# A change to a kernel

A Trainium2 kernel in Tile. Each change is traced through the code before it is run; then its result is given, and at the end why.

## The inputs

From the reference program:

~~~python
kernel_name = 'mk_xattn_ffn_d2_seqx_r8_df4a0a'
~~~

The reference program's inputs, by name, type and shape:

~~~text
x: float32 [64, 64, 128]
ctx_768: float32 [64, 64, 96]
mask_BxS_bf1: bool [64, 64]
mask_BxS2_bf1: bool [64, 64]
L0_xattn_Wq: float32 [128, 128]
L0_xattn_Wk: float32 [96, 128]
L0_xattn_Wv: float32 [96, 128]
L0_xattn_W_film_in: float32 [128, 256]
L0_xattn_b_film_in: float32 [256]
L0_xattn_W_film_out: float32 [128, 256]
L0_xattn_b_film_out: float32 [256]
L0_xattn_g_norm_in: float32 [128]
L0_xattn_b_norm_in: float32 [128]
L0_xattn_g_norm_out: float32 [128]
L0_xattn_b_norm_out: float32 [128]
L0_xattn_g_ffn: float32 [128]
L0_xattn_b_ffn: float32 [128]
L0_xattn_W1: float32 [128, 512]
L0_xattn_b1: float32 [512]
L0_xattn_W2: float32 [512, 128]
L0_xattn_b2: float32 [128]
L0_xattn_log_dt: float32 [128]
L0_xattn_A_re: float32 [128, 64]
L0_xattn_A_im: float32 [128, 64]
L0_xattn_C_re: float32 [128, 64]
L0_xattn_C_im: float32 [128, 64]
L0_xattn_D_skip: float32 [128]
L0_xattn_mod_gate: float32 []
L0_ffn_rw1: float32 [128, 512]
L0_ffn_rb1: float32 [512]
L0_ffn_rw2: float32 [512, 8]
L0_ffn_rb2: float32 [8]
L0_ffn_ew1: float32 [8, 128, 512]
L0_ffn_eb1: float32 [8, 512]
L0_ffn_ew2: float32 [8, 512, 128]
L0_ffn_eb2: float32 [8, 128]
L1_xattn_Wq: float32 [128, 128]
L1_xattn_bq: float32 [128]
L1_xattn_Wk: float32 [96, 128]
L1_xattn_bk: float32 [128]
L1_xattn_Wv: float32 [96, 128]
L1_xattn_bv: float32 [128]
L1_xattn_Wo: float32 [128, 128]
L1_xattn_bo: float32 [128]
L1_xattn_scale: float32 [1]
L1_ffn_Wg: float32 [8, 128]
L1_ffn_W1: float32 [8, 256, 128]
L1_ffn_b1: float32 [8, 256]
L1_ffn_A1: float32 [8, 16, 128]
L1_ffn_B1: float32 [8, 256, 16]
L1_ffn_W2: float32 [8, 128, 256]
L1_ffn_b2: float32 [8, 128]
L1_ffn_A2: float32 [8, 16, 256]
L1_ffn_B2: float32 [8, 128, 16]
L1_ffn_W3: float32 [8, 256, 128]
L1_ffn_b3: float32 [8, 256]
L1_ffn_A3: float32 [8, 16, 128]
L1_ffn_B3: float32 [8, 256, 16]
~~~

## The kernel

This version passes the check below.

~~~python
import math
from contextlib import ExitStack
import numpy as np
import concourse.bass as bass
import concourse.tile as tile
from concourse import mybir
from concourse._compat import with_exitstack
from concourse.masks import make_identity
F32 = mybir.dt.float32
I32 = mybir.dt.int32
U32 = mybir.dt.uint32
U8 = mybir.dt.uint8
AF = mybir.ActivationFunctionType
ALU = mybir.AluOpType
AX = mybir.AxisListType
PSUM = bass.MemoryType.PSUM
DRAM = bass.MemoryType.DRAM
P = 128
NT = 32
NG = 8
GT = 4
EPS = 1e-5
TAKEN = -3.0e38
MASKED = -1.0e30
E8 = 8
CAP = 512
NSLOT = E8 * CAP
PV = {}
_at = 0
for _n, _w in (
    ("log_dt", 1), ("D_skip", 1), ("g_ffn", 1), ("b_ffn", 1), ("b1", 4), ("rb1", 4),
    ("bq", 1), ("bk", 1), ("bv", 1), ("eb1", 32), ("lb1", 16), ("lb3", 16),
    ("A_re", 64), ("A_im", 64), ("C_re", 64), ("C_im", 64),
):
    PV[_n] = (_at, _w)
    _at += _w
NPV = _at
RV = {}
_at = 0
for _n, _w in (
    ("g_in", 128), ("b_in", 128), ("g_out", 128), ("b_out", 128), ("b2", 128), ("bo", 128),
    ("eb2", 1024), ("bf_in", 256), ("bf_out", 256), ("rb2", 8), ("mod_gate", 1), ("scale", 1),
):
    RV[_n] = (_at, _w)
    _at += _w
NRV = _at
def bc(ap, axis, n):
    a = ap.unsqueeze(axis)
    shape = list(a.shape)
    shape[axis] = n
    return a.to_broadcast(shape)
def pipelined(stages, beside=()):
    todo, live, beside = list(stages), [], list(beside)
    end = object()
    while todo or live:
        if todo:
            live.append(todo.pop(0))
        live = [s for s in live if next(s, end) is not end]
        beside = [s for s in beside if next(s, end) is not end]
    for s in beside:
        for _ in s:
            pass
@with_exitstack
def fused_kernel(ctx: ExitStack, tc: tile.TileContext, d, out):
    nc = tc.nc
    V, A, G, T = nc.vector, nc.scalar, nc.gpsimd, nc.tensor
    cst = ctx.enter_context(tc.tile_pool(name="cst", bufs=1))
    wk = ctx.enter_context(tc.tile_pool(name="wk", bufs=2))
    sm = ctx.enter_context(tc.tile_pool(name="sm", bufs=3))
    pst = ctx.enter_context(tc.tile_pool(name="pst", bufs=2, space=PSUM))
    psm = ctx.enter_context(tc.tile_pool(name="psm", bufs=4, space=PSUM))
    pss = ctx.enter_context(tc.tile_pool(name="pss", bufs=2, space=PSUM))
    dram = ctx.enter_context(tc.tile_pool(name="dram", bufs=1, space=DRAM))
    def pt():
        return pst.tile([P, 512], F32, tag="t", name="pt")
    def pm():
        return psm.tile([P, 512], F32, tag="m", name="pm")
    def ps():
        return pss.tile([P, 512], F32, tag="s", name="ps")
    def w4(tag, **kw):
        return wk.tile([P, GT, P], F32, tag=tag, name=tag, **kw)
    x_v = d["x"].rearrange("(n p) c -> p n c", p=P)
    ctx_v = d["ctx"].rearrange("(n p) c -> p n c", p=P)
    out_v = out.rearrange("(n p) c -> p n c", p=P)
    X = []
    for g in range(NG):
        X.append(cst.tile([P, GT, P], F32, tag=f"X{g}", name=f"X{g}"))
    ctxT = [cst.tile([96, 512], F32, tag=f"ctxT{g}", name=f"ctxT{g}") for g in range(NG)]
    nc.sync.dma_start(X[0], x_v[:, 0:GT, :])
    pv = cst.tile([P, NPV], F32, name="pv")
    nc.sync.dma_start(pv, d["pv"])
    rv = cst.tile([P, NRV], F32, name="rv")
    nc.scalar.dma_start(rv, d["rv"].to_broadcast([P, NRV]))
    def col(name, i=0):
        a, _ = PV[name]
        return pv[:, a + i : a + i + 1]
    def cols(name):
        a, w = PV[name]
        return pv[:, a : a + w]
    def row(name):
        a, w = RV[name]
        return rv[:, a : a + w]
    def load(name, shape, src, eng=nc.sync):
        t = cst.tile(shape, F32, tag=name, name=name)
        eng.dma_start(t, src)
        return t
    Wq0 = load("Wq0", [P, P], d["Wq0"])
    Wk0 = load("Wk0", [96, P], d["Wk0"])
    Wv0 = load("Wv0", [96, P], d["Wv0"])
    WF = load("WF", [P, 512], d["WF"])
    vm8 = cst.tile([P, NT, 64], U8, name="vm8")
    for b2 in range(2):
        nc.scalar.dma_start(
            vm8[64 * b2 : 64 * b2 + 64],
            bc(d["vmask"].rearrange("(n two) g -> two n g", two=2)[b2], 0, 64),
        )
    tm8 = cst.tile([P, NT], U8, name="tm8")
    nc.scalar.dma_start(tm8, d["tmask"])
    W1 = load("W1", [P, 512], d["W1"])
    W2 = load("W2", [P, 4, P], d["W2"].rearrange("(c p) e -> p c e", p=P))
    rw1 = load("rw1", [P, 512], d["rw1"])
    rw2 = load("rw2", [P, 4, E8], d["rw2"].rearrange("p (c e) -> p c e", e=E8))
    Wq1 = load("Wq1", [P, P], d["Wq1"])
    Wk1 = load("Wk1", [96, P], d["Wk1"])
    Wv1 = load("Wv1", [96, P], d["Wv1"])
    Wo1 = load("Wo1", [P, P], d["Wo1"])
    WgT = load("WgT", [P, E8], d["WgT"])
    lb2 = load("lb2", [E8, P], d["lb2"])
    ident = cst.tile([P, P], F32, name="ident")
    make_identity(nc, ident)
    ones = cst.tile([P, P], F32, name="ones")
    G.memset(ones, 1.0)
    mhalf = cst.tile([P, GT], F32, name="mhalf")
    G.memset(mhalf, -0.5)
    tri = cst.tile([P, P], F32, name="tri")
    G.affine_select(
        out=tri, in_=ones, compare_op=ALU.is_gt, fill=0.0, base=0, pattern=[[1, P]], channel_multiplier=-1
    )
    I2 = cst.tile([P, 64], F32, name="I2")
    V.tensor_tensor(I2, ident[:, 0:64], ident[:, 64:128], ALU.add)
    def block_mask(name, width, n):
        m = cst.tile([P, n], F32, tag=name, name=name)
        G.affine_select(
            out=m, in_=ones[:, 0:n], compare_op=ALU.is_ge, fill=0.0, base=0,
            pattern=[[-width, n]], channel_multiplier=1,
        )
        G.affine_select(
            out=m, in_=m, compare_op=ALU.is_ge, fill=0.0, base=width - 1,
            pattern=[[width, n]], channel_multiplier=-1,
        )
        return m
    m32 = block_mask("m32", 32, 4)
    m64 = block_mask("m64", 64, 2)
    m8 = block_mask("m8", 8, 16)
    mh = cst.tile([P, 4], F32, name="mh")
    V.tensor_reduce(mh, m8.rearrange("p (r h) -> p h r", h=4), AX.X, ALU.add)
    iota8 = cst.tile([P, E8], F32, name="iota8")
    G.iota(iota8, pattern=[[1, E8]], base=0, channel_multiplier=0, allow_small_or_imprecise_dtypes=True)
    tm4 = cst.tile([P, NT], F32, name="tm4")
    V.tensor_copy(tm4, tm8)
    V.tensor_scalar(tm4, tm4, 0.25, None, ALU.mult)
    mg = row("mod_gate")
    V.tensor_scalar(WF, WF, mg, None, ALU.mult)
    fb = cst.tile([P, 512], F32, name="fb")
    V.tensor_scalar(fb[:, 0:256], row("bf_in"), mg, None, ALU.mult)
    V.tensor_scalar(fb[:, 256:512], row("bf_out"), mg, None, ALU.mult)
    V.tensor_scalar(fb[:, 0:128], fb[:, 0:128], 1.0, None, ALU.add)
    V.tensor_scalar(fb[:, 256:384], fb[:, 256:384], 1.0, None, ALU.add)
    disp = dram.tile([NSLOT, P], F32, name="disp")
    eo_d = dram.tile([NSLOT, P], F32, name="eo_d")
    zero = cst.tile([P, 512], F32, name="zero")
    G.memset(zero, 0.0)
    nc.sync.dma_start(
        disp.rearrange("(p a b) c -> p a (b c)", p=P, b=4), bc(zero, 1, NSLOT // P // 4)
    )
    def ln_stats(src, keep=None):
        st = sm.tile([P, GT, 6], F32, tag="st", name="st")
        for j in range(GT):
            V.bn_stats(st[:, j, :], src[:, j, :])
        mv = keep if keep is not None else sm.tile([P, GT, 2], F32, tag="mv", name="mv")
        for j in range(GT):
            V.bn_aggr(mv[:, j, :], st[:, j, :])
        ve = sm.tile([P, GT], F32, tag="ve", name="ve")
        G.tensor_scalar(ve, mv[:, :, 1], EPS, None, ALU.add)
        G.tensor_tensor(mv[:, :, 1], ve, mhalf, ALU.pow)
        return mv
    def ln_apply(dst, src, mv):
        for j in range(GT):
            V.tensor_scalar(dst[:, j, :], src[:, j, :], mv[:, j, 0:1], mv[:, j, 1:2], ALU.subtract, ALU.mult)
    def to_features(src):
        t = pt()
        for j in range(GT):
            T.transpose(t[:, j * P : (j + 1) * P], src[:, j, :], ident)
        return t
    l0 = ExitStack()
    big = l0.enter_context(tc.tile_pool(name="big", bufs=1))
    stat = [big.tile([P, GT, 2], F32, tag=f"stat{g}", name=f"stat{g}") for g in range(NG)]
    cT = [big.tile([P, 512], F32, tag=f"cT{g}", name=f"cT{g}") for g in range(NG)]
    XC = [big.tile([P, P, 16], F32, tag=f"XC{h}", name=f"XC{h}") for h in range(2)]
    BT = big.tile([P, P, 64], F32, name="BT")
    def s4d_kernel():
        bt, x1 = BT.rearrange("p d l -> p (d l)"), XC[1].rearrange("p d n -> p (d n)")
        place = {}
        def s(tag, n=64, parts=P):
            at = place.setdefault(tag, sum(-(-w // 64) * 64 for w in width.values()))
            width[tag] = n
            assert at + n <= 2048
            return x1[0:parts, at : at + n]
        width = {}
        def tt(o, a, b, op, eng=G):
            eng.tensor_tensor(o, a, b, op)
            return o
        Are, Aim, Cre, Cim = (cols(n) for n in ("A_re", "A_im", "C_re", "C_im"))
        ebase = s("ebase")
        G.memset(ebase, math.e)
        fix = 1.0 - math.log(float(np.float32(math.e)))
        def exp_to(o, x, n):
            t = s("exc", n)
            G.tensor_tensor(o, ebase[:, 0:n], x, ALU.pow)
            G.tensor_scalar(t, x, fix, 1.0, ALU.mult, ALU.add)
            G.tensor_tensor(o, o, t, ALU.mult)
        dt = s("dt", 1)
        exp_to(dt, col("log_dt"), 1)
        are, th = s("are"), s("th")
        V.tensor_scalar(are, Are, dt, None, ALU.mult)
        V.tensor_scalar(th, Aim, dt, None, ALU.mult)
        er = s("er")
        exp_to(er, are, 64)
        k = s("k")
        V.tensor_scalar(k, th, 1.0 / (2 * math.pi), 12582912.0, ALU.mult, ALU.add)
        V.tensor_scalar(k, k, -12582912.0, None, ALU.add)
        c1 = 6.28125
        c2 = 0.00193500518798828125
        c3 = 2 * math.pi - c1 - c2
        for c in (c1, c2, c3):
            V.scalar_tensor_tensor(th, k, -c, th, ALU.mult, ALU.add)
        V.tensor_scalar(th, th, math.pi, -math.pi, ALU.min, ALU.max)
        sn, sh = s("sn"), s("sh")
        A.activation(sn, th, AF.Sin)
        A.activation(sh, th, AF.Sin, scale=0.5)
        cs = s("cs")
        tt(cs, sh, sh, ALU.mult)
        V.tensor_scalar(cs, cs, -2.0, 1.0, ALU.mult, ALU.add)
        zr, zi = s("zr0"), s("zi0")
        tt(zr, er, cs, ALU.mult)
        tt(zi, er, sn, ALU.mult)
        z1 = s("z1")
        V.tensor_scalar(z1, zr, -1.0, None, ALU.add)
        ta, tb = s("ta"), s("tb")
        nr, ni = s("nr"), s("ni")
        tt(ta, Cre, z1, ALU.mult)
        tt(tb, Cim, zi, ALU.mult)
        tt(nr, ta, tb, ALU.subtract)
        ta, tb = s("ta"), s("tb")
        tt(ta, Cre, zi, ALU.mult)
        tt(tb, Cim, z1, ALU.mult)
        tt(ni, ta, tb, ALU.add)
        q = s("q")
        ta, tb = s("ta"), s("tb")
        tt(ta, Are, Are, ALU.mult)
        tt(tb, Aim, Aim, ALU.mult)
        tt(q, ta, tb, ALU.add)
        V.reciprocal(q, q)
        V.tensor_scalar(q, q, 2.0, None, ALU.mult)
        yield
        Wr = bt[:, 0:4096].rearrange("p (l n) -> p l n", n=64)
        Wi = bt[:, 4096:6144].rearrange("p (l n) -> p l n", n=64)
        ta, tb = s("ta"), s("tb")
        tt(ta, nr, Are, ALU.mult)
        tt(tb, ni, Aim, ALU.mult)
        tt(ta, ta, tb, ALU.add)
        tt(Wr[:, 0, :], ta, q, ALU.mult)
        ta, tb = s("ta"), s("tb")
        tt(ta, ni, Are, ALU.mult)
        tt(tb, nr, Aim, ALU.mult)
        tt(ta, ta, tb, ALU.subtract)
        tt(Wi[:, 0, :], ta, q, ALU.mult)
        t1 = bt[:, 6144:8192].rearrange("p (l n) -> p l n", n=64)
        L = 1
        while L < 64:
            yield
            zrb, zib = bc(zr, 1, L), bc(zi, 1, L)
            tt(t1[:, 0:L], Wi[:, 0:L], zib, ALU.mult)
            tt(Wr[:, L : 2 * L], Wr[:, 0:L], zrb, ALU.mult)
            if L == 32:
                yield
            tt(Wr[:, L : 2 * L], Wr[:, L : 2 * L], t1[:, 0:L], ALU.subtract)
            if L < 32:
                tt(t1[:, 0:L], Wr[:, 0:L], zib, ALU.mult)
                tt(Wi[:, L : 2 * L], Wi[:, 0:L], zrb, ALU.mult)
                tt(Wi[:, L : 2 * L], Wi[:, L : 2 * L], t1[:, 0:L], ALU.add)
                ta, tb = s("ta"), s("tb")
                zr2, zi2 = s(f"zr{L.bit_length() % 2}"), s(f"zi{L.bit_length() % 2}")
                tt(ta, zr, zr, ALU.mult)
                tt(tb, zi, zi, ALU.mult)
                tt(zr2, ta, tb, ALU.subtract)
                tt(zi2, zr, zi, ALU.mult)
                tt(zi2, zi2, zi2, ALU.add)
                zr, zi = zr2, zi2
            L *= 2
        yield
        kp = s("kp")
        V.tensor_reduce(kp, Wr, AX.X, ALU.add)
        V.tensor_tensor(kp[:, 0:1], kp[:, 0:1], col("D_skip"), ALU.add)
        t = pt()
        T.transpose(t[0:64, 0:P], kp, ident)
        kT = s("kT", P, 64)
        V.tensor_copy(kT, t[0:64, 0:P])
        flip = s("flip", 127, 64)
        G.memset(flip, 0.0)
        G.affine_select(
            out=flip, in_=flip, compare_op=ALU.not_equal, fill=1.0, base=-63,
            pattern=[[1, 127]], channel_multiplier=1,
        )
        for l0_ in range(0, 64, 4):
            if l0_ % 16 == 0:
                yield
            t = pm()
            for i in range(4):
                l = l0_ + i
                for b2 in range(2):
                    T.matmul(
                        t[64 * b2 : 64 * b2 + 64, i * P : (i + 1) * P], flip[:, 63 - l : 127 - l], kT,
                        start=True, stop=True,
                    )
            A.copy(BT[:, :, l0_ : l0_ + 4].rearrange("p d l -> p l d"), t.rearrange("p (l d) -> p l d", l=4))
    wa = l0.enter_context(tc.tile_pool(name="wa", bufs=2))
    SC0 = 1.0 / float(np.sqrt(32).astype(np.float32))
    def attn0(g, pp, sh):
        if pp == 0:
            if g > 0:
                nc.sync.dma_start(X[g], x_v[:, GT * g : GT * g + GT, :])
            cx = wa.tile([P, GT, 96], F32, tag="cx", name="cx")
            nc.sync.dma_start(cx, ctx_v[:, GT * g : GT * g + GT, :])
            mv = ln_stats(X[g], stat[g])
            sh["xt"] = xt = w4("xt")
            ln_apply(xt, X[g], mv)
            t = pt()
            for j in range(GT):
                T.transpose(t[0:96, j * P : (j + 1) * P], cx[:, j, :], ident)
            A.copy(ctxT[g], t[0:96, :])
            t = to_features(xt)
            xT = wk.tile([P, 512], F32, tag="xT", name="xT")
            A.copy(xT, t)
            k = pm()
            T.matmul(k, Wk0, ctxT[g], start=True, stop=True)
            sh["Kz"] = Kz = wa.tile([P, 8, 4, 64], F32, tag="big", name="Kz")
            kv = k.rearrange("p (b k) -> p b k", k=64)
            for h in range(4):
                A.activation(Kz[:, :, h, :], kv, AF.Copy, scale=m32[:, h : h + 1])
            q = pm()
            T.matmul(q, Wq0, xT, start=True, stop=True)
            sh["qT"] = qT = wa.tile([P, 512], F32, tag="qT", name="qT")
            A.copy(qT, q)
            sh["mb"] = mb = wa.tile([P, GT, 64], F32, tag="mb", name="mb")
            V.tensor_scalar(mb, vm8[:, GT * g : GT * g + GT, :], -1.0, -MASKED, ALU.add, ALU.mult)
        yield
        s_ps = ps()
        for jj in range(2):
            j = 2 * pp + jj
            for b2 in range(2):
                T.matmul(
                    s_ps[64 * b2 : 64 * b2 + 64, jj * 256 : (jj + 1) * 256],
                    sh["qT"][:, j * P + 64 * b2 : j * P + 64 * b2 + 64], sh["Kz"][:, 2 * j + b2, :, :],
                    start=True, stop=True,
                )
        yield
        s = wa.tile([P, 8, 64], F32, tag="s", name="s")
        V.tensor_tensor(
            s.rearrange("p (j h) g -> p j h g", h=4), s_ps.rearrange("p (j h g) -> p j h g", j=2, h=4),
            bc(sh["mb"][:, 2 * pp : 2 * pp + 2, :], 2, 4), ALU.add,
        )
        mx = wa.tile([P, 8, 4, 8], F32, tag="mx", name="mx")
        rep = wa.tile([P, 8, 64], F32, tag="rep", name="rep")
        e = wa.tile([P, 8, 64], F32, tag="e", name="e")
        for n in range(4):
            for r in range(8):
                cur = s if n == 0 else rep
                V.max(mx[:, r, n, :], cur[:, r, :])
                V.match_replace(rep[:, r, :], mx[:, r, n, :], cur[:, r, :], TAKEN)
            if n == 0:
                V.tensor_tensor(e, s, mx[:, :, 0, 0:1].to_broadcast([P, 8, 64]), ALU.subtract)
                A.activation(e, e, AF.Exp, scale=SC0)
        V.scalar_tensor_tensor(e, rep, TAKEN, e, ALU.is_equal, ALU.mult)
        den = sm.tile([P, 8], F32, tag="den", name="den")
        V.tensor_reduce(den, e, AX.X, ALU.add)
        V.reciprocal(den, den)
        V.tensor_tensor(
            den.rearrange("p (j h) -> p j h", h=4), den.rearrange("p (j h) -> p j h", h=4),
            bc(tm4[:, GT * g + 2 * pp : GT * g + 2 * pp + 2], 2, 4), ALU.mult,
        )
        V.tensor_tensor(e, e, bc(den, 2, 64), ALU.mult)
        am = wa.tile([P, 2, 64], F32, tag="am", name="am")
        V.tensor_reduce(am, e.rearrange("p (j h) g -> p j g h", h=4), AX.X, ALU.add)
        am2 = wa.tile([P, 2, 2, 64], F32, tag="am2", name="am2")
        for b2 in range(2):
            A.activation(am2[:, :, b2, :], am, AF.Copy, scale=m64[:, b2 : b2 + 1])
        if pp == 0:
            mv = ln_stats(sh["xt"])
            sh["xl"] = xl = w4("xl")
            ln_apply(xl, sh["xt"], mv)
            G.tensor_tensor(xl, xl, bc(row("g_in"), 1, GT), ALU.mult)
            G.tensor_tensor(xl, xl, bc(row("b_in"), 1, GT), ALU.add)
        yield
        t = pt()
        for jj in range(2):
            T.transpose(t[:, jj * P : (jj + 1) * P], am2[:, jj, :, :].rearrange("p a g -> p (a g)"), ident)
        if pp == 0:
            sh["amT"] = wa.tile([P, 512], F32, tag="amT", name="amT")
        amT = sh["amT"]
        A.copy(amT[:, 256 * pp : 256 * pp + 256], t[:, 0:256])
        if pp == 0:
            return
        v = pm()
        for j in range(GT):
            T.matmul(v[:, j * P : (j + 1) * P], ctxT[g][:, j * P : (j + 1) * P], Wv0, start=True, stop=True)
        Vg = wa.tile([P, GT, P], F32, tag="Vg", name="Vg")
        A.copy(Vg.rearrange("p j c -> p (j c)"), v)
        c = pm()
        for j in range(GT):
            T.matmul(c[:, j * P : (j + 1) * P], Vg[:, j, :], amT[:, j * P : (j + 1) * P], start=True, stop=True)
        A.copy(cT[g], c)
        yield
        for p2 in range(2):
            f = film(g, p2, 0)
            xp = sh["xl"][:, 2 * p2 : 2 * p2 + 2, :]
            V.tensor_tensor(xp, xp, f[:, :, 0:128], ALU.mult)
            n = (GT * g + 2 * p2) % 16
            V.tensor_tensor(
                XC[g // 4][:, :, n : n + 2].rearrange("p d n -> p n d"), xp, f[:, :, 128:256], ALU.add
            )
    def film(g, pp, which):
        f_ps = pm()
        for jj in range(2):
            j = 2 * pp + jj
            T.matmul(
                f_ps[:, jj * 256 : (jj + 1) * 256], cT[g][:, j * P : (j + 1) * P],
                WF[:, 256 * which : 256 * which + 256], start=True, stop=True,
            )
        f = wa.tile([P, 2, 256], F32, tag="f", name="f")
        V.tensor_tensor(
            f, f_ps.rearrange("p (j c) -> p j c", j=2), bc(fb[:, 256 * which : 256 * which + 256], 1, 2), ALU.add
        )
        return f
    def conv(h):
        for d0 in range(0, P, 32):
            for b2 in range(2):
                r = slice(64 * b2, 64 * b2 + 64)
                y = pm()
                for dd in range(32):
                    T.matmul(
                        y[r, dd * 16 : (dd + 1) * 16], BT[r, d0 + dd, :], XC[h][r, d0 + dd, :],
                        start=True, stop=True,
                    )
                A.copy(XC[h][r, d0 : d0 + 32, :].rearrange("p d n -> p (d n)"), y[r, :])
                yield
    def post0(g):
        xt = w4("xt")
        ln_apply(xt, X[g], stat[g])
        xs = w4("xl")
        n0 = (GT * g) % 16
        for pp in range(2):
            f = film(g, pp, 1)
            yv = XC[g // 4][:, :, n0 + 2 * pp : n0 + 2 * pp + 2].rearrange("p d n -> p n d")
            xp = xs[:, 2 * pp : 2 * pp + 2, :]
            V.tensor_tensor(xp, yv, f[:, :, 0:128], ALU.mult)
            V.tensor_tensor(xp, xp, f[:, :, 128:256], ALU.add)
        G.tensor_tensor(xs, xt, xs, ALU.add)
        xtb = w4("xtb", bufs=3)
        G.tensor_tensor(xtb, xs, bc(row("b2"), 1, GT), ALU.add)
        mv = ln_stats(xs)
        yield
        hn = w4("hn")
        ln_apply(hn, xs, mv)
        t = to_features(hn)
        hT = wk.tile([P, 512], F32, tag="xT", name="hT")
        V.tensor_scalar(hT, t, col("g_ffn"), col("b_ffn"), ALU.mult, ALU.add)
        gl = wa.tile([P, 4, 512], F32, tag="big", name="gl")
        for c in range(4):
            h_ps = pm()
            T.matmul(h_ps, W1[:, c * P : (c + 1) * P], hT, start=True, stop=True)
            A.activation(gl[:, c, :], h_ps, AF.Gelu, bias=col("b1", c))
        yield
        o = pm()
        for j in range(GT):
            for c in range(4):
                T.matmul(
                    o[:, j * P : (j + 1) * P], gl[:, c, j * P : (j + 1) * P], W2[:, c, :],
                    start=(c == 0), stop=(c == 3),
                )
        yield
        V.tensor_tensor(xtb, o.rearrange("p (j c) -> p j c", j=GT), xtb, ALU.add)
        mv = ln_stats(xtb)
        on = w4("hn")
        ln_apply(on, xtb, mv)
        G.tensor_tensor(on, on, bc(row("g_out"), 1, GT), ALU.mult)
        G.tensor_tensor(on, on, bc(row("b_out"), 1, GT), ALU.add)
        G.tensor_tensor(X[g], X[g], on, ALU.add)
    def first_layer():
        s4d, conv0 = s4d_kernel(), conv(0)
        def halves():
            yield from s4d
        sh = [{} for _ in range(NG)]
        pipelined([attn0(g, pp, sh[g]) for g in range(4) for pp in range(2)], [s4d])
        pipelined([attn0(g, pp, sh[g]) for g in range(4, NG) for pp in range(2)], [conv0])
        pipelined([post0(g) for g in range(4)], [conv(1)])
        pipelined([post0(g) for g in range(4, NG)])
    first_layer()
    l0.close()
    if UPTO < 2:
        for g in range(NG):
            nc.sync.dma_start(out_v[:, GT * g : GT * g + GT, :], X[g])
        return
    l1 = ExitStack()
    ew = l1.enter_context(tc.tile_pool(name="ew", bufs=1))
    we = l1.enter_context(tc.tile_pool(name="we", bufs=2))
    ew1 = ew.tile([P, E8, 512], F32, name="ew1")
    ew2 = ew.tile([P, E8, 4, P], F32, name="ew2")
    for e in range(E8):
        nc.sync.dma_start(ew1[:, e, :], d["ew1"][e])
        nc.sync.dma_start(ew2[:, e, :, :], d["ew2"][e].rearrange("(c p) k -> p c k", p=P))
    ldif = ew.tile([P, NT], F32, name="ldif")
    kept = ew.tile([P, 2, NT], F32, name="kept")
    gidx = ew.tile([P, 2, NT], I32, name="gidx")
    sidx = ew.tile([P, 2, NT], I32, name="sidx")
    cum = ew.tile([P, NT + 1, E8], F32, name="cum")
    V.memset(cum[:, 0, :], 0.0)
    def route(g):
        n0, n1 = GT * g, GT * g + GT
        mv = ln_stats(X[g])
        xn = we.tile([P, GT, P], F32, tag="xn", name="xn", bufs=3)
        ln_apply(xn, X[g], mv)
        t = to_features(xn)
        xT = wk.tile([P, 512], F32, tag="xT", name="xT")
        A.copy(xT, t)
        hr = we.tile([P, 4, 512], F32, tag="h", name="hr")
        for c in range(4):
            h_ps = pm()
            T.matmul(h_ps, rw1[:, c * P : (c + 1) * P], xT, start=True, stop=True)
            A.activation(hr[:, c, :], h_ps, AF.Relu, bias=col("rb1", c))
        l_ps = ps()
        for j in range(GT):
            for c in range(4):
                T.matmul(
                    l_ps[:, j * E8 : (j + 1) * E8], hr[:, c, j * P : (j + 1) * P], rw2[:, c, :],
                    start=(c == 0), stop=(c == 3),
                )
        lg = sm.tile([P, GT, E8], F32, tag="lg", name="lg")
        V.tensor_tensor(
            lg, l_ps[:, 0 : GT * E8].rearrange("p (j e) -> p j e", e=E8), bc(row("rb2"), 1, GT), ALU.add
        )
        mx, oh, ef = top2(lg)
        V.tensor_tensor(ldif[:, n0:n1], mx[:, :, 1], mx[:, :, 0], ALU.subtract)
        sel = sm.tile([P, GT, E8], F32, tag="sel", name="sel")
        V.tensor_tensor(sel, oh[:, 0], oh[:, 1], ALU.add)
        for j in range(GT):
            V.tensor_tensor(cum[:, n0 + j + 1, :], cum[:, n0 + j, :], sel[:, j, :], ALU.add)
        p_ps = ps()
        T.matmul(p_ps[:, 0 : GT * E8], tri, sel.rearrange("p j e -> p (j e)"), start=True, stop=False)
        T.matmul(
            p_ps[:, 0 : GT * E8], ones, cum[:, n0:n1, :].rearrange("p j e -> p (j e)"), start=False, stop=True
        )
        po = sm.tile([P, 2, GT, E8], F32, tag="po", name="po")
        V.tensor_tensor(
            po, oh, bc(p_ps[:, 0 : GT * E8].rearrange("p (j e) -> p j e", e=E8), 1, 2), ALU.mult
        )
        pos = sm.tile([P, 2, GT], F32, tag="pos", name="pos")
        V.tensor_reduce(pos, po, AX.X, ALU.add)
        V.tensor_scalar(kept[:, :, n0:n1], pos, float(CAP), None, ALU.is_lt)
        pc = sm.tile([P, 2, GT], F32, tag="pc", name="pc")
        V.tensor_scalar(pc, pos, CAP - 1.0, None, ALU.min)
        V.scalar_tensor_tensor(pc, ef, float(CAP), pc, ALU.mult, ALU.add)
        V.tensor_copy(gidx[:, :, n0:n1], pc)
        V.tensor_scalar(pos, pos, float(CAP), 65536.0, ALU.is_ge, ALU.mult)
        V.tensor_tensor(pos, pos, pc, ALU.add)
        V.tensor_copy(sidx[:, :, n0:n1], pos)
        for j in range(GT):
            for k in range(2):
                scatter(xn[:, j, :], sidx[:, k, n0 + j : n0 + j + 1])
    def top2(lg):
        mx = sm.tile([P, GT, 8], F32, tag="mx8", name="mx8")
        ix = sm.tile([P, GT, 8], U32, tag="ix8", name="ix8")
        for j in range(GT):
            V.max(mx[:, j, :], lg[:, j, :])
            V.max_index(ix[:, j, :], mx[:, j, :], lg[:, j, :])
        ef = sm.tile([P, 2, GT], F32, tag="ef", name="ef")
        V.tensor_copy(ef, ix[:, :, 0:2].rearrange("p j k -> p k j"))
        oh = sm.tile([P, 2, GT, E8], F32, tag="oh", name="oh")
        for k in range(2):
            V.tensor_tensor(oh[:, k], bc(iota8, 1, GT), bc(ef[:, k, :], 2, E8), ALU.is_equal)
        return mx, oh, ef
    scattered = []
    def scatter(rows, idx):
        q = G.indirect_dma_start(
            out=disp[:, :], out_offset=bass.IndirectOffsetOnAxis(ap=idx, axis=0),
            in_=rows, in_offset=None, bounds_check=NSLOT - 1, oob_is_err=False,
        )
        for o in scattered:
            tc.declare_no_dep(q.ins, o.ins, reason="every slot is written by one token at most")
        scattered.append(q)
    def expert(e):
        dx = we.tile([P, 4, P], F32, tag="dx", name="dx")
        nc.sync.dma_start(dx, disp[e * CAP : (e + 1) * CAP, :].rearrange("(s p) c -> p s c", p=P))
        t = to_features(dx)
        dT = wk.tile([P, 512], F32, tag="xT", name="dT")
        V.tensor_copy(dT, t)
        h = we.tile([P, 4, 512], F32, tag="h", name="h")
        for c in range(4):
            h_ps = pm()
            T.matmul(h_ps, ew1[:, e, c * P : (c + 1) * P], dT, start=True, stop=True)
            if c % 2:
                V.tensor_scalar(h[:, c, :], h_ps, col("eb1", 4 * e + c), 0.0, ALU.add, ALU.max)
            else:
                A.activation(h[:, c, :], h_ps, AF.Relu, bias=col("eb1", 4 * e + c))
        o = pm()
        for j in range(4):
            for c in range(4):
                T.matmul(
                    o[:, j * P : (j + 1) * P], h[:, c, j * P : (j + 1) * P], ew2[:, e, c, :],
                    start=(c == 0), stop=(c == 3),
                )
        eo = we.tile([P, 4, P], F32, tag="eo", name="eo")
        V.tensor_tensor(
            eo, o.rearrange("p (j c) -> p j c", j=4), bc(row("eb2")[:, e * P : (e + 1) * P], 1, 4), ALU.add
        )
        nc.sync.dma_start(eo_d[e * CAP : (e + 1) * CAP, :].rearrange("(s p) c -> p s c", p=P), eo)
    def pair_weights(dif, n, pool):
        w = pool.tile([P, 2, n], F32, tag="pw", name="pw")
        A.activation(w[:, 1, :], dif, AF.Exp)
        V.tensor_scalar(w[:, 0, :], w[:, 1, :], 1.0, None, ALU.add)
        V.reciprocal(w[:, 0, :], w[:, 0, :])
        V.tensor_tensor(w[:, 1, :], w[:, 1, :], w[:, 0, :], ALU.mult)
        return w
    def combine(g, w):
        for j in range(GT):
            n = GT * g + j
            for k in range(2):
                ga = we.tile([P, P], F32, tag="ga", name="ga", bufs=8)
                G.indirect_dma_start(
                    out=ga, out_offset=None, in_=eo_d[:, :],
                    in_offset=bass.IndirectOffsetOnAxis(ap=gidx[:, k, n : n + 1], axis=0),
                    bounds_check=NSLOT - 1, oob_is_err=False,
                )
                V.scalar_tensor_tensor(X[g][:, j, :], ga, w[:, k, n : n + 1], X[g][:, j, :], ALU.mult, ALU.add)
    for g in range(NG):
        route(g)
    for e in range(E8):
        expert(e)
    w = pair_weights(ldif, NT, ew)
    V.tensor_tensor(w, w, kept, ALU.mult)
    for g in range(NG):
        combine(g, w)
    l1.close()
    if UPTO < 3:
        for g in range(NG):
            nc.sync.dma_start(out_v[:, GT * g : GT * g + GT, :], X[g])
        return
    lw = ctx.enter_context(tc.tile_pool(name="lw", bufs=1))
    W1e = lw.tile([P, E8, 256], F32, name="W1e")
    W3e = lw.tile([P, E8, 256], F32, name="W3e")
    W2e = lw.tile([P, E8, 2, P], F32, name="W2e")
    nc.sync.dma_start(W1e, d["lW1"].rearrange("p (e h) -> p e h", e=E8))
    nc.sync.dma_start(W3e, d["lW3"].rearrange("p (e h) -> p e h", e=E8))
    nc.sync.dma_start(W2e, d["lW2"].rearrange("p (e c h) -> p e c h", e=E8, c=2))
    with tc.tile_pool(name="lora", bufs=1) as lp:
        lo = {}
        for n in ("A1", "B1", "A2", "B2", "A3", "B3"):
            w_ = d["l" + n].shape[1]
            lo[n] = lp.tile([16, E8, w_ // E8], F32, name="l" + n)
            nc.scalar.dma_start(lo[n], d["l" + n].rearrange("r (e k) -> r e k", e=E8))
        for e in range(0, E8, 2):
            for W, a_, b_ in ((W1e, "A1", "B1"), (W3e, "A3", "B3")):
                u = pm()
                for i in range(2):
                    T.matmul(u[:, 256 * i : 256 * i + 256], lo[a_][:, e + i, :], lo[b_][:, e + i, :], start=True, stop=True)
                wv = W[:, e : e + 2, :].rearrange("p e h -> p (e h)")
                V.tensor_tensor(wv, u, wv, ALU.add)
            u = pm()
            for i in range(2):
                for c in range(2):
                    at = (2 * i + c) * P
                    T.matmul(
                        u[:, at : at + P], lo["A2"][:, e + i, c * P : (c + 1) * P], lo["B2"][:, e + i, :],
                        start=True, stop=True,
                    )
            wv = W2e[:, e : e + 2].rearrange("p e c h -> p (e c h)")
            V.tensor_tensor(wv, u, wv, ALU.add)
    rms = lw.tile([P, 4], F32, name="rms")
    V.tensor_scalar(rms, m32, row("scale"), None, ALU.mult)
    l2 = ExitStack()
    wf = l2.enter_context(tc.tile_pool(name="wf", bufs=2))
    w1 = l2.enter_context(tc.tile_pool(name="wf1", bufs=1))
    vmk = w1.tile([P, 8, 2, 8], F32, name="vmk")
    for a in range(2):
        V.tensor_copy(vmk[:, :, a, :], m64[:, a : a + 1].unsqueeze(2).to_broadcast([P, 8, 8]))
    smk = w1.tile([P, 4, 2, 2], F32, name="smk")
    for a in range(2):
        V.tensor_copy(smk[:, :, a, :], m64[:, a : a + 1].unsqueeze(2).to_broadcast([P, 4, 2]))
    Vz = [w1.tile([P, 8, 16, 9], F32, tag=f"Vz{i}", name=f"Vz{i}") for i in range(2)]
    for i in range(2):
        V.tensor_copy(
            Vz[i][:, :, :, 8], bc(vmk[:, :, :, 0].rearrange("p a b -> p (a b)"), 1, 8)
        )
    def attn1(g):
        mv = ln_stats(X[g])
        xn = w4("xt")
        ln_apply(xn, X[g], mv)
        G.tensor_tensor(X[g], X[g], bc(row("bo"), 1, GT), ALU.add)
        t = to_features(xn)
        xT = wk.tile([P, 512], F32, tag="xT", name="xT")
        A.copy(xT, t)
        q = pm()
        T.matmul(q, Wq1, xT, start=True, stop=True)
        qb = wf.tile([P, 512], F32, tag="qb", name="qb")
        A.activation(qb, q, AF.Identity, bias=col("bq"))
        k = pm()
        T.matmul(k, Wk1, ctxT[g], start=True, stop=True)
        kb = wf.tile([P, 512], F32, tag="kb", name="kb")
        A.activation(kb, k, AF.Identity, bias=col("bk"))
        Qz = wf.tile([P, 8, 4, 64], F32, tag="Qz", name="Qz")
        Kz = wf.tile([P, 8, 4, 64], F32, tag="Kz", name="Kz")
        for i in range(4):
            V.tensor_scalar(
                Qz[:, :, i, :], qb.rearrange("p (b q) -> p b q", q=64), rms[:, i : i + 1], None, ALU.mult
            )
            V.tensor_scalar(
                Kz[:, :, i, :], kb.rearrange("p (b q) -> p b q", q=64), mh[:, i : i + 1], None, ALU.mult
            )
        vz = Vz[g % 2]
        for b0 in range(0, 8, 4):
            v = pm()
            for b in range(4):
                for i in range(2):
                    T.matmul(
                        v[64 * i : 64 * i + 64, b * P : (b + 1) * P],
                        ctxT[g][:, (b0 + b) * 64 : (b0 + b) * 64 + 64], Wv1, start=True, stop=True,
                    )
            for b in range(4):
                V.tensor_tensor(
                    vz[:, b0 + b, :, 0:8], v[:, b * P : (b + 1) * P].rearrange("p (h c) -> p h c", c=8),
                    vmk.rearrange("p a b c -> p (a b) c"), ALU.mult,
                )
        o_all = pm()
        for j in range(GT):
            av = pss.tile([P, 2, 144], F32, tag="s", name="av")
            for bb in range(2):
                b = 2 * j + bb
                s_ps = pm()
                for rr in range(2):
                    T.matmul(
                        s_ps[:, rr * 256 : (rr + 1) * 256], Qz[:, b, 2 * rr : 2 * rr + 2, :], Kz[:, b, :, :],
                        start=True, stop=True,
                    )
                sv = s_ps.rearrange("p (h k) -> p h k", k=64)
                mxs = sm.tile([P, 8], F32, tag="mxs", name="mxs")
                V.tensor_reduce(mxs, sv, AX.X, ALU.max)
                e = wf.tile([P, 8, 64], F32, tag="e1", name="e1")
                V.tensor_tensor(e, sv, bc(mxs, 2, 64), ALU.subtract)
                A.activation(e, e, AF.Exp)
                ef = e.rearrange("p h k -> p (h k)")
                t = pt()
                for i in range(4):
                    T.transpose(t[:, i * P : (i + 1) * P], ef[:, i * P : (i + 1) * P], ident)
                eT = wf.tile([P, 512], F32, tag="eT", name="eT")
                A.copy(eT, t)
                vb = vz[:, b].rearrange("p (rr r2 hp h2) c -> p rr hp r2 (h2 c)", rr=2, r2=2, hp=2)
                for i in range(4):
                    T.matmul(
                        av[:, bb, i * 36 : (i + 1) * 36], eT[:, i * P : (i + 1) * P], vb[:, i // 2, i % 2, :, :],
                        start=True, stop=True,
                    )
            a9 = av.rearrange("p b (h c) -> p (b h) c", c=9)
            rc = sm.tile([P, 2, 16], F32, tag="rc", name="rc")
            V.reciprocal(rc.rearrange("p b h -> p (b h)"), a9[:, :, 8])
            V.tensor_tensor(rc, rc, bc(smk.rearrange("p a b c -> p (a b c)"), 1, 2), ALU.mult)
            on = wf.tile([P, 2, P], F32, tag="on", name="on")
            V.tensor_tensor(
                on.rearrange("p b (h c) -> p (b h) c", c=8), a9[:, :, 0:8],
                bc(rc.rearrange("p b h -> p (b h)"), 2, 8), ALU.mult,
            )
            for bb in range(2):
                T.matmul(
                    o_all[:, (2 * j + bb) * 64 : (2 * j + bb) * 64 + 64], on[:, bb, :], I2, start=True, stop=True
                )
        oT = wf.tile([P, 512], F32, tag="oT", name="oT")
        A.activation(oT, o_all, AF.Identity, bias=col("bv"))
        o = pm()
        for j in range(GT):
            T.matmul(o[:, j * P : (j + 1) * P], oT[:, j * P : (j + 1) * P], Wo1, start=True, stop=True)
        V.tensor_tensor(X[g], o.rearrange("p (j c) -> p j c", j=GT), X[g], ALU.add)
    for g in range(NG):
        attn1(g)
    l2.close()
    if UPTO < 4:
        for g in range(NG):
            nc.sync.dma_start(out_v[:, GT * g : GT * g + GT, :], X[g])
        return
    wg = ctx.enter_context(tc.tile_pool(name="wg", bufs=2))
    def ffn1(g):
        mv = ln_stats(X[g])
        xn = w4("xt")
        ln_apply(xn, X[g], mv)
        t = to_features(xn)
        xT = wk.tile([P, 512], F32, tag="xT", name="xT")
        A.copy(xT, t)
        l_ps = ps()
        for j in range(GT):
            T.matmul(l_ps[:, j * E8 : (j + 1) * E8], xT[:, j * P : (j + 1) * P], WgT, start=True, stop=True)
        lg = sm.tile([P, GT, E8], F32, tag="lg", name="lg")
        V.tensor_copy(lg, l_ps[:, 0 : GT * E8].rearrange("p (j e) -> p j e", e=E8))
        mx, oh, _ = top2(lg)
        dif = sm.tile([P, GT], F32, tag="dif", name="dif")
        V.tensor_tensor(dif, mx[:, :, 1], mx[:, :, 0], ALU.subtract)
        w = pair_weights(dif, GT, sm)
        V.tensor_tensor(oh, oh, bc(w, 3, E8), ALU.mult)
        gate = sm.tile([P, GT, E8], F32, tag="gate", name="gate")
        V.tensor_tensor(gate, oh[:, 0], oh[:, 1], ALU.add)
        t = ps()
        for j in range(GT):
            T.transpose(t[0:E8, j * P : (j + 1) * P], gate[:, j, :], ident)
        gT = wg.tile([E8, 512], F32, tag="gT", name="gT")
        V.tensor_copy(gT, t[0:E8, :])
        b_ps = pm()
        for j in range(GT):
            T.matmul(b_ps[:, j * P : (j + 1) * P], gT[:, j * P : (j + 1) * P], lb2, start=True, stop=True)
        V.tensor_tensor(X[g], b_ps.rearrange("p (j c) -> p j c", j=GT), X[g], ALU.add)
        for e in range(E8):
            gg = wg.tile([P, 2, 512], F32, tag="gg", name="gg")
            for c in range(2):
                h1 = pm()
                T.matmul(h1, W1e[:, e, c * P : (c + 1) * P], xT, start=True, stop=True)
                h3 = pm()
                T.matmul(h3, W3e[:, e, c * P : (c + 1) * P], xT, start=True, stop=True)
                s1 = wg.tile([P, 512], F32, tag="s1", name="s1", bufs=3)
                A.activation(s1, h1, AF.Silu, bias=col("lb1", 2 * e + c))
                V.scalar_tensor_tensor(gg[:, c, :], h3, col("lb3", 2 * e + c), s1, ALU.add, ALU.mult)
            y = pss.tile([P, 512], F32, tag="s", name="y")
            for j in range(GT):
                for c in range(2):
                    T.matmul(
                        y[:, j * P : (j + 1) * P], gg[:, c, j * P : (j + 1) * P], W2e[:, e, c, :],
                        start=(c == 0), stop=(c == 1),
                    )
            yg = wg.tile([P, GT, P], F32, tag="yg", name="yg", bufs=3)
            V.tensor_tensor(yg, y.rearrange("p (j c) -> p j c", j=GT), bc(gate[:, :, e], 2, P), ALU.mult)
            G.tensor_tensor(X[g], X[g], yg, ALU.add)
        nc.sync.dma_start(out_v[:, GT * g : GT * g + GT, :], X[g])
    for g in range(NG):
        ffn1(g)
UPTO = 4
_SHAPE = (64, 64, 128)
def _layout(i):
    f = lambda n: np.asarray(i[n])
    a0, f0, a1, f1 = "L0_xattn_", "L0_ffn_", "L1_xattn_", "L1_ffn_"
    def chunks(v):
        return v.reshape(-1, P).T
    order = np.arange(P).reshape(2, 2, 2, 2, 8).transpose(0, 2, 1, 3, 4).ravel()
    vec = {
        "log_dt": f(a0 + "log_dt")[:, None], "D_skip": f(a0 + "D_skip")[:, None],
        "g_ffn": f(a0 + "g_ffn")[:, None], "b_ffn": f(a0 + "b_ffn")[:, None],
        "b1": chunks(f(a0 + "b1")), "rb1": chunks(f(f0 + "rb1")),
        "bq": f(a1 + "bq")[:, None], "bk": f(a1 + "bk")[:, None], "bv": f(a1 + "bv")[order][:, None],
        "eb1": chunks(f(f0 + "eb1").ravel()), "lb1": chunks(f(f1 + "b1").ravel()),
        "lb3": chunks(f(f1 + "b3").ravel()),
        "A_re": f(a0 + "A_re"), "A_im": f(a0 + "A_im"), "C_re": f(a0 + "C_re"), "C_im": f(a0 + "C_im"),
    }
    rows = {
        "g_in": f(a0 + "g_norm_in"), "b_in": f(a0 + "b_norm_in"), "g_out": f(a0 + "g_norm_out"),
        "b_out": f(a0 + "b_norm_out"), "b2": f(a0 + "b2"), "bo": f(a1 + "bo"), "eb2": f(f0 + "eb2").ravel(),
        "bf_in": f(a0 + "b_film_in"), "bf_out": f(a0 + "b_film_out"), "rb2": f(f0 + "rb2"),
        "mod_gate": f(a0 + "mod_gate").reshape(1), "scale": f(a1 + "scale").reshape(1),
    }
    d = {
        "x": f("x").reshape(-1, P),
        "ctx": f("ctx_768").reshape(-1, 96),
        "tmask": f("mask_BxS_bf1").reshape(NT, P).T.view(np.uint8),
        "vmask": f("mask_BxS2_bf1").view(np.uint8),
        "pv": np.concatenate([vec[n] for n in PV], axis=1),
        "rv": np.concatenate([rows[n] for n in RV])[None, :],
        "Wq0": f(a0 + "Wq"), "Wk0": f(a0 + "Wk"), "Wv0": f(a0 + "Wv"),
        "WF": np.concatenate([f(a0 + "W_film_in"), f(a0 + "W_film_out")], axis=1),
        "W1": f(a0 + "W1"), "W2": f(a0 + "W2"),
        "rw1": f(f0 + "rw1"),
        "rw2": f(f0 + "rw2").reshape(4, P, E8).transpose(1, 0, 2).reshape(P, -1),
        "ew1": f(f0 + "ew1"), "ew2": f(f0 + "ew2"),
        "Wq1": f(a1 + "Wq"), "Wk1": f(a1 + "Wk"), "Wv1": f(a1 + "Wv"), "Wo1": f(a1 + "Wo")[order],
        "WgT": f(f1 + "Wg").T, "lb2": f(f1 + "b2"),
        "lW1": f(f1 + "W1").transpose(2, 0, 1).reshape(P, -1),
        "lW3": f(f1 + "W3").transpose(2, 0, 1).reshape(P, -1),
        "lW2": f(f1 + "W2").reshape(E8, P, 2, P).transpose(3, 0, 2, 1).reshape(P, -1),
        "lA1": f(f1 + "A1").transpose(1, 0, 2).reshape(16, -1),
        "lA2": f(f1 + "A2").transpose(1, 0, 2).reshape(16, -1),
        "lA3": f(f1 + "A3").transpose(1, 0, 2).reshape(16, -1),
        "lB1": f(f1 + "B1").transpose(2, 0, 1).reshape(16, -1),
        "lB2": f(f1 + "B2").transpose(2, 0, 1).reshape(16, -1),
        "lB3": f(f1 + "B3").transpose(2, 0, 1).reshape(16, -1),
    }
    return {k: np.ascontiguousarray(v) for k, v in d.items()}
def kernel(**inputs):
    import concourse.bacc as bacc
    from concourse.bass_utils import run_bass_kernel_spmd
    arrays = {f"in_{k}": v for k, v in _layout(inputs).items()}
    nc = bacc.Bacc("TRN2", target_bir_lowering=False, num_devices=1)
    d = {
        k[3:]: nc.dram_tensor(k, v.shape, mybir.dt.from_np(v.dtype), kind="ExternalInput").ap()
        for k, v in arrays.items()
    }
    out = nc.dram_tensor("out_0", (NT * P, P), F32, kind="ExternalOutput").ap()
    with tile.TileContext(nc) as tc:
        fused_kernel(tc, d, out)
    r = run_bass_kernel_spmd(nc, [arrays], core_ids=[0])
    return r.results[0]["out_0"].reshape(_SHAPE)
~~~

## The check

Each version is built for the chip and then run in the instruction-level simulator with its race detector on. The run must end, and the outputs must be finite and agree with the reference within bounds. A version can fail by a data race, a semaphore race, a deadlock, NaN or inf, wrong values, a read of memory that it has not written, or a refusal by the build. The simulator fills memory that was never written with NaN and refuses most reads of bytes that still belong to an earlier tile. Tile gives a tile its slot at its first write; tiles of one tag take their slots in the order in which the code first writes them, while other ready work may be reordered; a deadlock over slots is found when the kernel is built.

## Change 1, to the kernel above

~~~diff
--- before.py
+++ after.py
@@ -429,6 +429,7 @@
             V.tensor_tensor(
                 XC[g // 4][:, :, n : n + 2].rearrange("p d n -> p n d"), xp, f[:, :, 128:256], ALU.add
             )
+        sh["done"] = True
     def film(g, pp, which):
         f_ps = pm()
         for jj in range(2):
@@ -453,7 +454,7 @@
                         start=True, stop=True,
                     )
                 A.copy(XC[h][r, d0 : d0 + 32, :].rearrange("p d n -> p (d n)"), y[r, :])
-                yield
+            yield
     def post0(g):
         xt = w4("xt")
         ln_apply(xt, X[g], stat[g])
@@ -496,16 +497,18 @@
         G.tensor_tensor(on, on, bc(row("g_out"), 1, GT), ALU.mult)
         G.tensor_tensor(on, on, bc(row("b_out"), 1, GT), ALU.add)
         G.tensor_tensor(X[g], X[g], on, ALU.add)
-    def first_layer():
-        s4d, conv0 = s4d_kernel(), conv(0)
-        def halves():
-            yield from s4d
-        sh = [{} for _ in range(NG)]
-        pipelined([attn0(g, pp, sh[g]) for g in range(4) for pp in range(2)], [s4d])
-        pipelined([attn0(g, pp, sh[g]) for g in range(4, NG) for pp in range(2)], [conv0])
-        pipelined([post0(g) for g in range(4)], [conv(1)])
-        pipelined([post0(g) for g in range(4, NG)])
-    first_layer()
+    def convolutions():
+        yield from s4d_kernel()
+        for h in range(2):
+            while "done" not in shared[4 * h + 3]:
+                yield
+            yield from conv(h)
+    shared = [{} for _ in range(NG)]
+    pipelined(
+        [attn0(g, pp, shared[g]) for g in range(NG) for pp in range(2)] + [post0(g) for g in range(4)],
+        [convolutions()],
+    )
+    pipelined([post0(g) for g in range(4, NG)])
     l0.close()
     if UPTO < 2:
         for g in range(NG):
~~~

### Trace

1. Hunks in diff order.
 - `sh["done"] = True` at the end of `attn0`: a Python flag reached only by `pp == 1`, because `pp == 0` returns earlier. No buffer is touched.
 - The `yield` in `conv` is dedented: one pause per `d0` (4 in all) instead of one per `(d0, b2)` (8). It affects the trace order of `pm` tiles (tag `m`) and of `XC[h]`.
 - `first_layer` is replaced by one `pipelined` call over 16 `attn0` and 4 `post0` stages, with `convolutions()` beside it, then a second call for `post0(4..7)`. It changes the trace order on tags `xt`, `xl`, `f`, `big`, `xT`, `m` and on `XC`.

2. Round arithmetic. `pipelined` pops one stage per round (`live.append(todo.pop(0))`), steps every live stage in list order, and only then steps `beside`. Stage i therefore starts in round i, counting from 0. `attn0(g,0)` is i = 2g, `attn0(g,1)` is i = 2g+1, and `post0(g)` is i = 16+g for g in 0..3.
 `attn0` with `pp == 0` takes 4 steps: set-up, scores, softmax, transposes. With `pp == 1` it takes 5, the fifth being the `film` loop that ends in `done`.
 First trip: `attn0(0,0)` steps in rounds 0 to 3, and `attn0(0,1)` in rounds 1 to 5. Middle: `attn0(3,1)`, i = 7, sets `done` in round 11. Last: `attn0(7,1)`, i = 15, sets it in round 19.

3. Can `convolutions()` spin for ever on `while "done" not in shared[4 * h + 3]`? Each spin yields, the live stages advance without it, and the flags appear in rounds 11 and 19. The Python loop ends. The name `shared` is bound before `pipelined` first calls `next`, so the closure finds it.

4. When is conv(0) traced relative to `post0(0)`? The yields of `s4d_kernel`: one after `q`, six at the tops of L = 1, 2, 4, 8, 16, 32, one extra at L = 32, one after the loop, and four at `l0_` = 0, 16, 32, 48. That makes 13, falling in rounds 0 to 12. In round 13 the generator finishes, `done` for group 3 is present, and conv(0) traces `d0 = 0`. Round 14 gives 32, round 15 gives 64, and round 16 gives 96.
 `post0(0)` starts in round 16, and live stages step before `beside`. Its first step reads `yv = XC[g // 4][:, :, n0 + 2 * pp : n0 + 2 * pp + 2]` over all 128 d. Columns d = 96..127 are therefore read before the `A.copy(XC[h][r, d0 : d0 + 32, :]...)` that convolves them. Tile orders accesses as traced, so that copy would wait behind the read. `post0(0)` would take unconvolved input for 32 channels of 512 tokens. These are finite wrong numbers if the kernel were to run. `post0(1)`, in round 17, comes after `d0 = 96` and is clean.

5. conv(1): round 17 leaves conv(0) and finds no `done` for group 7. Round 19 finds it, and the blocks fall in rounds 19 to 22. If stages end earlier, the trailing `for s in beside` drains it. `post0(4..7)` belong to the second call, so `XC[1]` is complete for them. That place holds.

6. Does mixing `post0` with live `attn0` stages upset slot lifetimes? Take tag `xl`, from `wk` with `bufs=2` and no override in `w4("xl")`.
 `attn0(g,0)` first writes `xl` in its step 3, round 2g+2. The last reader is `V.tensor_tensor(xp, xp, f[:, :, 0:128], ALU.mult)` and the add into `XC`, in step 5 of `attn0(g,1)`, round 2g+6.

7. Check of that last number: `attn0(g,1)` starts in round 2g+1, so its step 5 is round 2g+5, not 2g+6. Corrected: xl(5) spans rounds 12 to 15, xl(6) spans 14 to 17, xl(7) spans 16 to 19. Among `attn0` stages alone two slots suffice, since xl(7) takes the slot of xl(5).

8. Round 16 in list order: i = 13 (step 4), i = 14 (step 3, first write of xl(7)), i = 15 (step 2), i = 16 which is `post0(0)`. It executes `xs = w4("xl")`, a third tile on two slots. Both slots belong to xl(6) and xl(7), whose final readers are traced in rounds 17 and 19. The first write of `xs` is `V.tensor_tensor(xp, yv, f[:, :, 0:128], ALU.mult)`, so it must be held until xl(6) is released.

9. Can the scheduler pull the round-17 readers of xl(6) ahead of that write? Those readers use the result of `film(6, p2, 0)`, so tag `f` decides: `wa.tile([P, 2, 256], F32, tag="f")`, with `wa` at `bufs=2`.
 In code order the `f` tiles are: the pair of `attn0(5,1)` in round 15, then f_a and f_b of `post0(0)` in round 16 (`pp` = 0, 1), then f_c and f_d of `attn0(6,1)` in round 17. Tiles of one tag are first written in that order, so f_c cannot overtake f_a and f_b and needs a slot that one of them holds.
 f_a and f_b are each released only after their readers, the multiply and add into `xp`, which is a slice of `xs`. Those wait for an `xl` slot. An `xl` slot opens only when xl(6) has been read with f_c, or xl(7) with a still later `f` tile in round 19.

10. The cycle is closed: f_c waits for f_a's or f_b's slot; the release of either waits for the write of `xs`; `xs` waits for xl(6)'s slot; xl(6)'s release waits for the multiply that reads f_c. Every edge is a slot count of two or a data read, and none depends on engine timing. Reordering other ready work does not break it, and no third `f` or `xl` buffer exists.

11. Remaining tags, briefly. `xt`: xt(7) is last read in step 3 of i = 14, traced before `post0(0)` in round 16, so that slot can free. `big`: Kz(6) and Kz(7) are last read in step 2 of i = 13 and i = 15, rounds 14 and 16; `gl` of `post0(0)` is first written in round 17, after both. `m` tiles are evacuated in the step that fills them, although f_c's `f_ps` copy is itself caught behind the cycle. No operand, dtype or shape changes, so legality is untouched.

12. Weighing: two faults stand. The early read of d = 96..127 would give finite wrong values, but only at run time. The slot cycle between tags `xl` and `f` is met while scheduling round 16's instructions, before any execution, and it holds on every schedule. The forecast is a deadlock reported by the build, with wrong values masked behind it.

Verdict before the run: it deadlocks (chance of passing: 3 in 100).

### Result

The version deadlocked.

~~~text
DeadlockException: Deadlock detected!
Tile xl_2746 (needed by I-2752, InstTensorTensor from kernel.py::467) is waiting for a slot of tag 'xl' (without tag= or offset=, a tile's tag is its name) of pool 'wk' (bufs=2); all of that tag's slots are held by xl_2317, xl_2729.
Tile f_2848 (needed by I-2849, InstTensorTensor from kernel.py::442) is waiting for a slot of tag 'f' (without tag= or offset=, a tile's tag is its name) of pool 'wa' (bufs=2); all of that tag's slots are held by f_2750, f_2757.
Tile xt_3066 (needed by I-3067, InstTensorScalarPtr from kernel.py::189) is waiting for a slot of tag 'xt' (without tag= or offset=, a tile's tag is its name) of pool 'wk' (bufs=2); all of that tag's slots are held by xt_2741, xt_2971.
If the tiles on a line above must be live at the same time, raise bufs= for their tag or give some of them another tag.
  line 912, in kernel: with tile.TileContext(nc) as tc:
~~~

## Trying a fix

Steps 8 to 10 found it: xl_2746 is `xs` of `post0(0)`, and f_2848 is the `film` tile needed to release xl_2317; xt_3066 is likely a knock-on. Step 4's early read needs the same later start. `attn0(4, 1)` also enters `XC[1]` one round before `s4d_kernel` leaves it.

~~~diff
--- before.py
+++ after.py
@@ -506,5 +506,7 @@
     shared = [{} for _ in range(NG)]
     pipelined(
-        [attn0(g, pp, shared[g]) for g in range(NG) for pp in range(2)] + [post0(g) for g in range(4)],
+        [attn0(g, pp, shared[g]) for g in range(4) for pp in range(2)] + [iter(())]
+        + [attn0(g, pp, shared[g]) for g in range(4, NG) for pp in range(2)] + [iter(())]
+        + [post0(g) for g in range(4)],
         [convolutions()],
     )
~~~

The first empty stage moves the `XC[1]` write of `attn0(4, 1)` from round 13 to 14, after the last reads of `flip` and `kT`. With the second, `post0(0)` starts in round 18, after that round's last reads of xl(6) and after conv(0) ends in round 16. The later xs, gl and xtb tiles find slots in trace order. No space is added; the risk is a miscounted round. Chance of passing: 90 in 100.

The patched version passed the check.

The run confirms that the deadlock is gone and the outputs agree; the patched version was not run on a chip. "one round before `s4d_kernel` leaves it" is false: both fall in round 13, stages first. The patch cures the slot ring and gives up two rounds. No run tested either `iter(())` alone. The order on `XC` still rests on round counts; a flag like `done` could guard it.

## Why change 1 failed

The rule comes from the check's text and the message: tiles of one tag are first written in code order, and a tile waits until a slot of its tag is free. In straight code like this kernel's, no slot ring can close where, at each first write in trace order, some slot's earlier uses are all already traced. Before the change, each `post0` stood in a `pipelined` call after all `attn0` stages.

The second hazard, read from the code and not shown by a run alone, has another rule: scratch lent from a buffer has to be read for the last time before the owner's first write on the scratch's bytes is traced. In the first passing kernel, `[s4d]` was drained with groups 0 to 3, before `attn0(4, 1)` could write `XC[1]`.

On a chip. The build stops while the instructions are being ordered, so no program exists and nothing reaches a chip.

The trace in hindsight. The forecast was right. Steps 8 to 10 decided it, and the message bears out their ring between `xl` and `f`. Step 6's "round 2g+6" is false; the value is 2g+5, as step 7 corrects. Step 11's "`m` tiles are evacuated in the step that fills them" is false: `post0` fills `o = pm()` in its third step and reads it in its fourth.

Step 12's "two faults stand" misses a third. `XC[1]` is `s4d_kernel`'s scratch `x1`; `attn0(4,1)` writes it in round 13, before the `l0_` = 48 to 60 matmuls of that round read `kT` and `flip` there. Neither this fault nor step 4's early read was shown by a run, since the build stopped first. The patched version has neither: its `XC[1]` write falls in round 14, and `post0(0)` starts in round 18.

To carry over. When stages with shared tags join one software pipeline, list by round the first write and last read of each tile, and check whether at each first write some slot's earlier uses are all already traced. Where they are not, look for a ring: a tile's release that needs a slot, of the same tag or another, which the newcomer holds or comes before in code order, or which is held by a tile that cannot be released before the newcomer is written. Check by the same rounds any buffer lent as scratch, as `XC[1]` is here.
